# A change to a kernel

A Trainium2 kernel in raw Bass for eight cores. Each change is traced through the code before it is run; then its result is given, and at the end why.

## The inputs

From the reference program:

~~~python
kernel_name = 'mk_prb_d1_jaxref_2048_3200f4'
def setup_inputs(seed: int = 0):
    np.random.seed(seed)
    _w = jnp.asarray
    def _L0_attn_setup():
        import jax, jax.numpy as jnp
        import numpy as np
        D = 2048
        key = jax.random.key(seed)
        ks = jax.random.split(key, 5)
        scale = 1.0 / np.sqrt(D)
        x = jax.random.normal(ks[0], (4, 4096, D), dtype=jnp.float32)
        Wq = jax.random.normal(ks[1], (D, D), dtype=jnp.float32) * scale
        Wk = jax.random.normal(ks[2], (D, D), dtype=jnp.float32) * scale
        Wv = jax.random.normal(ks[3], (D, D), dtype=jnp.float32) * scale
        Wo = jax.random.normal(ks[4], (D, D), dtype=jnp.float32) * scale
        return {'x': x, 'Wq': Wq, 'Wk': Wk, 'Wv': Wv, 'Wo': Wo}
    _L0_attn_in = _L0_attn_setup()
    def _L0_ffn_setup():
        import jax, jax.numpy as jnp
        import numpy as np
        EPS = 1e-08
        def _quantize(w):
            gamma = jnp.mean(jnp.abs(w))
            return jnp.clip(jnp.round(w / (gamma + EPS)), -1.0, 1.0)
        def _bitlinear(x, w):
            return jnp.matmul(x, _quantize(w).T)
        key = jax.random.key(seed)
        k1, k2, k3, k4 = jax.random.split(key, 4)
        d, h = (2048, 5632)
        x = jax.random.normal(k1, (4, 2048, d), dtype=jnp.float32)
        w1 = jax.random.normal(k2, (h, d), dtype=jnp.float32)
        w2 = jax.random.normal(k3, (h, d), dtype=jnp.float32)
        w3 = jax.random.normal(k4, (d, h), dtype=jnp.float32)
        return {'x': x, 'w1': w1, 'w2': w2, 'w3': w3}
    _L0_ffn_in = _L0_ffn_setup()
    _d = {
        "L0_attn_x": _L0_attn_in["x"],
        "L0_attn_Wq": _L0_attn_in["Wq"],
        "L0_attn_Wk": _L0_attn_in["Wk"],
        "L0_attn_Wv": _L0_attn_in["Wv"],
        "L0_attn_Wo": _L0_attn_in["Wo"],
        "L0_ffn_w1": _L0_ffn_in["w1"],
        "L0_ffn_w2": _L0_ffn_in["w2"],
        "L0_ffn_w3": _L0_ffn_in["w3"],
    }
    _x0 = _d["L0_attn_x"]
    _d["L0_attn_x"] = jax.random.normal(jax.random.fold_in(jax.random.key(seed), 1), (4, 8192, 2048), dtype=_x0.dtype)
    del _x0
    return _d
~~~

## The kernel

This version passes the check below. Parts that the changes do not touch are left out, as marked.

~~~python
import numpy as np
import ml_dtypes
from contextlib import ExitStack
import concourse.bass as bass
import concourse.mybir as mybir
from concourse.bass_utils import run_bass_kernel_spmd
F32 = mybir.dt.float32
BF16 = mybir.dt.bfloat16
F16 = mybir.dt.float16
FP8 = mybir.dt.float8e4
AF = mybir.ActivationFunctionType
ALU = mybir.AluOpType
AX = mybir.AxisListType.X
D = 2048
HH = 5632
NB = 4
SEQ = 8192
T = 4096
G = 4
GT = 1024
NSUB = 8
EC = 16
HC = 44
NP = HC // 2
NT = T // 128
FG = 8
FT = 512
DENOM = float(np.float32(np.sqrt(np.float32(2048.0))) / np.float32(8192.0))
N_EL = float(HH * D)
GRAM = [(i, c) for i in range(EC - 1, -1, -1) for c in range(i // 4 + 1)]
PASSES = len(GRAM) // 8
PROD = [(0, 0, 0), (1, 5, 5), (2, 4, 4), (3, 2, 1), (0, 1, 2), (2, 6, 3), (3, 3, 6)]
STOP = (1, 4, 5, 6)
SIDE = [("cast", w, b) for w in (2, 1, 0) for b in range(EC)]
# ... lines 35 to 44 left out
S_HALF = len(SIDE)
SIDE += [("cast", 3, b) for b in range(EC // 2, EC)] + [("tern", 2, b) for b in range(NP, HC)]
NS = len(SIDE)
POS_Z, POS_A, POS_F, POS_O = 4, 20, 20 + 3 * G * EC, 20 + 3 * G * EC + 3 * NP
POS_END = POS_O + 7
A_FIN = 22
J_FIN = 4
def side_until(pos):
# ... lines 53 to 56 left out
    if pos < POS_F:
# ... lines 58 to 60 left out
        return S_ABS12 + -(-(S_T12 - S_ABS12) * (a - 3 * A_FIN - 3) // (3 * (G * EC - 1 - A_FIN)))
    if pos < POS_O:
        j = pos - POS_F + 1
        if j <= 3 * J_FIN + 3:
            return min(S_ABS3, S_T12 + -(-(S_ABS3 - S_T12) * j // (3 * J_FIN)))
        return S_ABS3 + -(-(S_HALF - S_ABS3) * (j - 3 * J_FIN - 3) // (3 * (NP - 1 - J_FIN)))
    return S_HALF + -(-(NS - S_HALF) * (pos - POS_O + 1) // 7)
def side_at(pos):
    return range(side_until(pos - 1) if pos else 0, side_until(pos))
def is_act(j):
    return SIDE[j][0] != "tern"
ACT_NO = [sum(is_act(i) for i in range(j)) for j in range(NS + 1)]
CAST_NO = [sum(SIDE[i][0] == "cast" for i in range(j)) for j in range(NS + 1)]
TERN_NO = [sum(SIDE[i][0] == "tern" for i in range(j)) for j in range(NS + 1)]
N12 = 2 * NP
WO_E = [(0, 3), (3, 6), (6, 9), (9, 12), (12, 14), (14, 16)]
O_UNITS = [("w3", k, u) for k in range(4) for u in range(2)] + [("wo", k, 0) for k in range(6)]
O_UNITS += [("w3", k, u) for k in range(4, 7) for u in range(2)]
NO = len(O_UNITS)
UPG = N12 + 2 * NO
WT = 4
O_END = {0: 2, 1: 4, 2: 6, 3: 8, "wo": 14, 4: 16, 5: 18, 6: 20}
J_A, J_F = side_until(POS_A - 1) + 3, side_until(POS_F - 1) - 3
SLOT, SLOT_NO, SLOT_PREV = [], [], []
for j in range(NS):
    free = [s for s in range(4 if J_A <= j < J_F else 3)]
    used = {s: max([i for i in range(j) if SLOT[i] == s], default=-1) for s in free}
    s = min(free, key=lambda k: used[k])
    SLOT_NO.append(SLOT.count(s) + 1)
    SLOT.append(s)
    SLOT_PREV.append(used[s])
def build_nc():
    nc = bass.Bass("TRN2", target_bir_lowering=False)
    xin = nc.dram_tensor("xin", [T, D], F32, kind="ExternalInput").ap()
    xprev = nc.dram_tensor("xprev", [T, D], F32, kind="ExternalInput").ap()
    wq_b = nc.dram_tensor("wq_b", [EC, 128, D], F32, kind="ExternalInput").ap()
    wk_b = nc.dram_tensor("wk_b", [EC, 128, D], F32, kind="ExternalInput").ap()
    wk_n = nc.dram_tensor("wk_n", [EC, 128, D], F32, kind="ExternalInput").ap()
    wv_b = nc.dram_tensor("wv_b", [EC, 128, D], F32, kind="ExternalInput").ap()
    wo_b = nc.dram_tensor("wo_b", [EC, 128, D], F32, kind="ExternalInput").ap()
    w1_b = nc.dram_tensor("w1_b", [HC, 128, D], F32, kind="ExternalInput").ap()
    w2_b = nc.dram_tensor("w2_b", [HC, 128, D], F32, kind="ExternalInput").ap()
    w3_b = nc.dram_tensor("w3_b", [HC, 128, D], F32, kind="ExternalInput").ap()
    eye_bi = nc.dram_tensor("eye_bi", [128, 128], BF16, kind="ExternalInput").ap()
    out = nc.dram_tensor("out", [T, D], F32, kind="ExternalOutput").ap()
    s_wqkv = nc.dram_tensor("s_wqkv", [3, EC, 128, D], BF16, kind="Internal").ap()
    s_wo = nc.dram_tensor("s_wo", [2, 128, EC * 1024], BF16, kind="Internal").ap()
    s_w12 = nc.dram_tensor("s_w12", [NP, 2, 128, 7 * 1024], FP8, kind="Internal").ap()
    s_w3 = nc.dram_tensor("s_w3", [2, 7, 2, 128, 11 * 512], FP8, kind="Internal").ap()
    s_xnT = nc.dram_tensor("s_xnT", [G, 128, EC * GT], F16, kind="Internal").ap()
    s_vh = nc.dram_tensor("s_vh", [G, 128, EC * GT], BF16, kind="Internal").ap()
    cast_src = [wq_b, wk_b, wv_b, wo_b]
    tern_src = [w1_b, w2_b, w3_b]
    MAP = 16512
    K = 1024
    def at(name, cols, dt, off):
        return nc.alloc_sbuf_tensor_at(name, [128, cols], dt, offset=MAP + off)
    sr = [at(f"sr{i}", D, F32, (169 * K + i * 8 * K) if i < 3 else 160 * K) for i in range(4)]
    slow = at("slow", D, FP8, 193 * K)
    sco = [at(f"sco{i}", D, BF16, 195 * K + i * 4 * K) for i in range(2)]
    sto = [at(f"sto{i}", 7 * 1024, FP8, 100 * K + i * 7 * K) for i in range(2)]
    sto3 = [at(f"sto3{i}", 7 * 512, FP8, 56 * K + i * 3584) for i in range(2)]
    xn = [at(f"xn{n}", D, F16, n * 4 * K) for n in range(NT)]
    gl_off = [sum(k // 4 + 1 for k in range(i)) * 512 for i in range(EC + 1)]
    gl = at("gl", gl_off[EC], BF16, 128 * K)
    gu_off = [sum(3 - k // 4 for k in range(i)) * 512 for i in range(EC + 1)]
    gu = at("gu", gu_off[EC], BF16, 64 * K)
    wvr = [at(f"wvr{i}", D, BF16, 88 * K + i * 4 * K) for i in range(3)]
    wkn = [at(f"wkn{i}", D, F32, 100 * K + i * 8 * K) for i in range(2)]
    xp = [at(f"xp{i}", D, F32, 128 * K + i * 8 * K) for i in range(5)] + sr[:3]
    xf = [at(f"xf{i}", D, F32, i * 8 * K) for i in range(3)]
    xt = [at(f"xt{i}", D, F16, 24 * K + i * 4 * K) for i in range(2)]
    sones = at("sones", GT, BF16, 203 * K)
    xnT = [at("xnT0", EC * GT, F16, 32 * K), at("xnT1", EC * GT, F16, 128 * K)]
    wr = [at(f"wr{i}", D, BF16, (116 * K + i * 4 * K) if i < 3 else (88 * K + (i - 3) * 4 * K))
          for i in range(6)]
    qb = [at(f"qb{i}", GT, BF16, 64 * K + i * 2 * K) for i in range(2)]
    kb = [at(f"kb{i}", GT, BF16, 68 * K + i * 2 * K) for i in range(2)]
    kvb = at("kvb", GT, F32, 72 * K)
    kvt = at("kvt", GT, F32, 76 * K)
    vhr = [at(f"vhr{i}", GT, BF16, 80 * K + i * 2 * K) for i in range(3)]
    X = at("X", 7 * 2048, F16, 0)
    wt = [at(f"wt{i}", 7 * 1024, FP8, 28 * K + i * 7 * K) for i in range(WT)]
    wtb = [at(f"wtb{i}", 3 * 1024, BF16, 28 * K + i * 7 * K) for i in range(WT)]
    HS = NP * 256
# ... lines 146 to 156 left out
    S = 205 * K
# ... lines 158 to 163 left out
    tall = at("tall", 4, F32, S + 1664)
    tneg = at("tneg", 4, F32, S + 1696)
    epst = at("epst", 1, F32, S + 1728)
    stats = [at(f"stats{i}", 24, F32, S + 1760 + i * 96) for i in range(2)]
# ... lines 168 to 171 left out
    def hs(place, j):
        t, p = (hidA, place) if place < 4 else (hidB, place - 4)
        return t[:, p * HS + j * 256:p * HS + (j + 1) * 256]
    def f2t(r, i):
        return (s1[0], s5[0], u2[0], s7[0]) if i == 0 else ob[r > 0]
    with ExitStack() as ctx:
        e = ctx.enter_context
        psA = e(nc.psum_tensor("psA", [128, 2048], F32))
        psB = e(nc.psum_tensor("psB", [128, 2048], F32))
        psX = [psA, psB]
        def bank(b):
            return psX[b // 4][:, (b % 4) * 512:(b % 4 + 1) * 512]
        def sem(name):
            return e(nc.semaphore(name))
        def sems(name, n):
            return [sem(f"{name}{i}") for i in range(n)]
        eye_ld = sem("eye_ld")
        xp_ld, xm_ld = sems("xp_ld", 8), sems("xm_ld", 3)
        wv_ld, wkn_ld = sems("wv_ld", 3), sems("wkn_ld", 2)
        sd_ld, sc_st = sems("sd_ld", 4), sems("sc_st", 2)
        st_st, st3_st = sems("st_st", 2), sems("st3_st", 2)
        wr_ld = sems("wr_ld", 6)
        xnT_st, vh_st = sems("xnT_st", 2), sems("vh_st", 3)
        X_ld, vhat_ld = sem("X_ld"), sem("vhat_ld")
        wt_ld, xr_ld, out_st = sems("wt_ld", WT), sems("xr_ld", 8), sems("out_st", 8)
        consts = sem("consts")
        ln_stat, ln_aggr, ln_rec, ln_nb = sem("ln_stat"), sem("ln_aggr"), sem("ln_rec"), sem("ln_nb")
        gram_evD, mir_evD = sem("gram_evD"), sem("mir_evD")
        z_ev, carry0 = sem("z_ev"), sem("carry0")
        t_low, side_d, t_sum = sem("t_low"), sem("side_d"), sem("t_sum")
        fin_sum, fin_t = sem("fin_sum"), sem("fin_t")
        kv_mul, kv_scan, kv_car, vh = sem("kv_mul"), sem("kv_scan"), sem("kv_car"), sem("vh")
        x_sum = sem("x_sum")
        f_u2, f_v22, f_c22, f_c12, f_c21 = [sem(n) for n in ("f_u2", "f_v22", "f_c22", "f_c12", "f_c21")]
        hid11, hid_w, h_sum = sem("hid11"), sem("hid_w"), sem("h_sum")
        o_u2, o_u7, o_v22, o_x = sem("o_u2"), sem("o_u7"), sem("o_v22"), sem("o_x")
        out_sum = sem("out_sum")
        ln_std, ln_norm = sem("ln_std"), sem("ln_norm")
        side_a = sem("side_a")
        gram_evA, mir_evA, tp_ev = sem("gram_evA"), sem("mir_evA"), sem("tp_ev")
        q_cp, k_cp = sem("q_cp"), sem("k_cp")
        f_s1, f_s5, f_s7, f_sg11, f_sg = sem("f_s1"), sem("f_s5"), sem("f_s7"), sem("f_sg11"), sem("f_sg")
        o_s1, o_s5 = sem("o_s1"), sem("o_s5")
        gram_mm, mir_mm, z_mm, tp_mm = sem("gram_mm"), sem("mir_mm"), sem("z_mm"), sem("tp_mm")
        w_mm, fin_mm, f_mm, o_mm = sem("w_mm"), sem("fin_mm"), sem("f_mm"), sem("o_mm")
        def unit_used(q, n):
            g, k = n // UPG, n % UPG
            if k < N12:
                q.wait_ge(f_mm, 7 * (g * NP + k // 2 + 1))
            else:
                q.wait_ge(o_mm, g * 2 * NO + k - N12 + 1)
        def side_done(q, j):
            if is_act(j):
                q.wait_ge(side_a, ACT_NO[j] + 1)
            else:
                q.wait_ge(side_d, TERN_NO[j] + 1)
        def cast_stored(q, k):
            q.wait_ge(sc_st[k % 2], 16 * (k // 2 + 1))
        def casts_stored(q, k):
            cast_stored(q, k)
            cast_stored(q, k - 1)
        def sync_program(q):
            def x_load(n):
                if n >= 3:
                    q.wait_ge(ln_norm, NT + n - 2)
                q.dma_start(out=xf[n % 3][:], in_=xin[n * 128:(n + 1) * 128, :]).then_inc(xm_ld[n % 3], 16)
            def wv_load(ec):
                cast_stored(q, ec)
                if ec >= 3:
                    q.wait_ge(z_mm, 4 * (ec - 2))
                q.dma_start(out=wvr[ec % 3][:], in_=s_wqkv[2, ec]).then_inc(wv_ld[ec % 3], 16)
            def wkn_load(ec):
                if ec >= 2:
                    q.wait_ge(z_ev, 4 * (ec - 1))
                q.dma_start(out=wkn[ec % 2][:], in_=wk_n[ec]).then_inc(wkn_ld[ec % 2], 16)
            def w_load(a, pi):
                ec, i = a % EC, 3 * a + pi
                if i >= 6:
                    q.wait_ge(w_mm, i - 5)
                elif i >= 3:
                    q.wait_ge(z_mm, 4 * EC)
                if a < EC:
                    if pi == 0:
                        cast_stored(q, 2 * EC + ec)
                    elif pi == 1:
                        cast_stored(q, EC + ec)
                q.dma_start(out=wr[i % 6][:], in_=s_wqkv[pi, ec]).then_inc(wr_ld[i % 6], 16)
            def vh_store(a):
                q.wait_ge(vh, a + 1)
                q.dma_start(out=s_vh[a // EC][:, (a % EC) * GT:(a % EC + 1) * GT],
                            in_=vhr[a % 3][:]).then_inc(vh_st[a % 3], 16)
            def X_load(g):
                src = s_xnT[g // 2].rearrange("p (d t) -> p d t", d=EC)
                for place in range(4):
                    dh, th = place // 2, place % 2
                    t0 = (g % 2) * FT + th * 256
                    q.dma_start(out=X[:, place * 2048:(place + 1) * 2048].rearrange("p (d t) -> p d t", d=8),
                                in_=src[:, 8 * dh:8 * dh + 8, t0:t0 + 256]).then_inc(X_ld, 16)
            def vhat_load(g):
                q.dma_start(out=vhat[:].rearrange("p (e t) -> p e t", e=EC),
                            in_=s_vh[g // 2].rearrange("p (e t) -> p e t", e=EC)[:, :, (g % 2) * FT:(g % 2 + 1) * FT]
                            ).then_inc(vhat_ld, 16)
            def xr_load(r):
                g, p = r // 2, r % 2
                for i in range(2):
                    for b in range(4):
                        row = g * FT + (b // 2) * 256 + i * 128
                        col = p * 1024 + (b % 2) * 512
                        if r:
                            q.wait_ge(out_st[4 * i + b], 16 * r)
                        q.dma_start(out=xr[r > 0][i][b][:], in_=xin[row:row + 128, col:col + 512]
                                    ).then_inc(xr_ld[4 * i + b], 16)
# ... lines 284 to 328 left out
            for a in range(G * EC):
                v = EC + a
                if a % EC == 0:
                    g = a // EC
                    q.wait_ge(tp_ev, 2 * NSUB * (g + 1))
                    for i in range(4):
                        q.dma_start(out=s_xnT[g][:, i * 4 * GT:(i + 1) * 4 * GT],
                                    in_=xnT[g % 2][:, i * 4 * GT:(i + 1) * 4 * GT]).then_inc(xnT_st[g % 2], 16)
                if a + 1 < G * EC:
                    for pi in range(3):
# ... lines 339 to 352 left out
            for g in range(FG):
                for n in range(g * UPG + (0 if g else WT), g * UPG + N12):
                    unit_load(n)
                for p in range(2):
# ... lines 357 to 359 left out
                    if p == 0:
# ... lines 361 to 364 left out
                        vhat_load(g)
                    if g == 0 and p == 1:
                        side_done(q, NS - 1)
                        q.wait_ge(side_a, ACT_NO[NS])
                    xr_load(2 * g + p)
                    for n in range(n0 + 4, n0 + 8):
                        unit_load(n)
                    if p == 1 and g + 1 < FG:
                        if g == 0:
                            q.wait_ge(xnT_st[1], 2 * 64)
# ... lines 375 to 377 left out
        def tensor_program(q):
            def gram_mms(p, u, n):
                i, c = GRAM[8 * p + u]
                w = 512 if c < i // 4 else (i % 4 + 1) * 128
                return q.matmul(bank(u)[:, 0:w], xn[n][:, i * 128:(i + 1) * 128],
                                xn[n][:, c * 512:c * 512 + w], start=(n == 0), stop=(n == NT - 1))
            def transposes(v):
                n, h = v // 2, v % 2
                q.wait_ge(ln_norm, NT + n + 1)
                if v:
                    q.wait_ge(tp_ev, v)
                for k in range(8):
                    c = 8 * h + k
                    ins = q.matmul(psB[:, 1024 + k * 128:1152 + k * 128], xt[n % 2][:, c * 128:(c + 1) * 128],
                                   eyeB[:], start=True, stop=True)
                ins.then_inc(tp_mm, 1)
            def project(ps, off, w, x):
                for d in range(16):
                    for h in range(2):
                        ins = q.matmul(ps[:, off + h * 512:off + (h + 1) * 512],
                                       w[:, d * 128:(d + 1) * 128],
                                       x[:, d * GT + h * 512:d * GT + (h + 1) * 512],
                                       start=(d == 0), stop=(d == 15))
                return ins
            q.wait_ge(eye_ld, 16)
            q.wait_ge(consts, 3)
            for p in range(PASSES):
                for n in range(NT - 4):
                    if p == 0:
                        q.wait_ge(ln_norm, n + 1)
                    for u in range(8):
                        if p and n == 0:
                            q.wait_ge((gram_evA, gram_evD)[u % 2], 4 * (p - 1) + u // 2 + 1)
                        gram_mms(p, u, n)
                if p == 0:
# ... lines 413 to 443 left out
            for a in range(G * EC):
# ... lines 445 to 468 left out
                if a == A_FIN:
                    q.wait_ge(fin_t, 2)
            for g in range(FG):
                last = (g + 1) * NP
                q.wait_ge(x_sum, 4 * (g + 1))
                for j in range(NP):
# ... lines 475 to 495 left out
                    for k, (b, pa, pb) in enumerate(PROD):
# ... lines 497 to 506 left out
                        elif k == 3:
# ... lines 508 to 511 left out
                            if n == J_FIN:
                                q.wait_ge(fin_t, 4)
                        elif k == 4:
                            q.wait_ge(f_s1, n + 1)
# ... lines 516 to 528 left out
                for p in range(2):
                    r = 2 * g + p
                    for o, (what, k, u) in enumerate(O_UNITS):
# ... lines 532 to 565 left out
                        else:
                            e0, e1 = WO_E[k]
                            if k == 0 and p == 0:
                                q.wait_ge(vhat_ld, 16 * (g + 1))
                            for b in (0, 2, 1, 3):
# ... lines 571 to 580 left out
                                for ee in range(e0, e1):
                                    for i in range(2):
                                        t0 = ee * FT + th * 256 + i * 128
                                        w0 = (ee - e0) * 1024 + c * 512
                                        ins = q.matmul(bank(4 * i + b), vhat[:, t0:t0 + 128],
                                                       wtb[n % WT][:, w0:w0 + 512],
                                                       start=(b == 1 and ee == 0),
                                                       stop=(b == 1 and ee == EC - 1),
                                                       skip_group_check=True)
                        ins.then_inc(o_mm, 1)
        def vector_program(q):
            def ln_stats(n):
                i = n - NT
                src = xp[n % 8] if n < NT else xf[i % 3]
                if n < NT:
                    q.wait_ge(xp_ld[n % 8], 16 * (n // 8 + 1))
                else:
                    q.wait_ge(xm_ld[i % 3], 16 * (i // 3 + 1))
                if n >= 2:
                    q.wait_ge(ln_aggr, n - 1)
                for j in range(4):
                    q.bn_stats(stats[n % 2][:, j * 6:(j + 1) * 6],
                               src[:, j * 512:(j + 1) * 512]).then_inc(ln_stat, 1)
                q.wait_ge(ln_stat, 4 * (n + 1))
                if n >= 2:
                    q.wait_ge(ln_nb, n - 1)
                    q.wait_ge(ln_std, n - 1)
                q.bn_aggr(mv[n % 2][:], stats[n % 2][:]).then_inc(ln_aggr, 1)
            def ln_scale(n):
                q.wait_ge(ln_std, n + 1)
                if n >= 2:
                    q.wait_ge(ln_norm, n - 1)
                q.reciprocal(rs[n % 2][:], sd[n % 2][:]).then_inc(ln_rec, 1)
                q.wait_ge(ln_rec, n + 1)
                q.tensor_scalar(nb[n % 2][:], mv[n % 2][:, 0:1], rs[n % 2][:], -1.0,
                                ALU.mult, ALU.mult).then_inc(ln_nb, 1)
            def ternary(j):
                _, m, b = SIDE[j]
                d = TERN_NO[j]
                q.wait_ge(sd_ld[SLOT[j]], 16 * SLOT_NO[j])
                if d == 0:
                    q.wait_ge(fin_t, 2)
                    q.wait_ge(z_ev, 4 * EC)
                if m == 2 and b == 0:
                    q.wait_ge(fin_t, 4)
                    q.wait_ge(w_mm, 3 * 3 * EC)
                    q.wait_ge(xnT_st[0], 2 * 64)
                if d:
                    q.wait_ge(side_d, d)
                q.tensor_scalar(slow[:], sr[SLOT[j]][:], tneg[:, m:m + 1], None, ALU.is_lt,
                                saturate=False).then_inc(t_low, 1)
                q.wait_ge(t_low, d + 1)
                if m < 2:
                    tile = 2 * (b // 2) + m
                    w = sto[tile % 2]
                    dst = w[:, (b % 2) * 2048:(b % 2 + 1) * 2048]
                    if b % 2 == 0 and tile >= 2:
                        q.wait_ge(st_st[tile % 2], 16 * (tile // 2))
                else:
                    tile = N12 + b
                    w = sto3[b % 2]
                    dst = w[:, 0:2048]
                    if b >= 2:
                        q.wait_ge(st3_st[b % 2], 16 * (b // 2))
                q.scalar_tensor_tensor(dst, sr[SLOT[j]][:], tall[:, m:m + 1], slow[:],
                                       ALU.is_gt, ALU.subtract, saturate=False).then_inc(side_d, 1)
                if m < 2 and b % 2 == 0:
                    return
                q.wait_ge(side_d, d + 1)
                s = [w[:, k * len_:(k + 1) * len_] for len_ in (1024 if m < 2 else 512,) for k in range(7)]
                if m < 2:
                    q.tensor_tensor(s[4], s[2], s[3], ALU.add, saturate=False).then_inc(t_sum, 1)
                    q.wait_ge(t_sum, 4 * tile + 1)
                    q.tensor_tensor(s[5], s[4], s[0], ALU.subtract, saturate=False).then_inc(t_sum, 1)
                    q.tensor_tensor(s[2], s[0], s[2], ALU.subtract, saturate=False).then_inc(t_sum, 1)
                    q.wait_ge(t_sum, 4 * tile + 2)
                    q.tensor_tensor(s[6], s[1], s[5], ALU.subtract, saturate=False).then_inc(t_sum, 1)
                else:
                    q.tensor_tensor(s[4], s[1], s[0], ALU.subtract, saturate=False).then_inc(t_sum, 1)
                    q.wait_ge(t_sum, 4 * tile + 1)
                    q.tensor_tensor(s[5], s[3], s[4], ALU.subtract, saturate=False).then_inc(t_sum, 1)
                    q.tensor_tensor(s[1], s[3], s[1], ALU.subtract, saturate=False).then_inc(t_sum, 1)
                    q.wait_ge(t_sum, 4 * tile + 2)
                    q.tensor_tensor(s[6], s[2], s[5], ALU.subtract, saturate=False).then_inc(t_sum, 1)
            def side(pos):
                for j in side_at(pos):
                    if not is_act(j):
                        ternary(j)
            def thresholds(m0, m1, src):
                q.tensor_scalar(tall[:, m0:m1], src, 0.5 / N_EL, 0.5e-8, ALU.mult,
                                ALU.add).then_inc(fin_t, 1)
                q.wait_ge(fin_t, 1 if m0 == 0 else 3)
                q.tensor_scalar(tneg[:, m0:m1], tall[:, m0:m1], -1.0, None, ALU.mult).then_inc(fin_t, 1)
            def X_sums(g):
                s = [X[:, k * 2048:(k + 1) * 2048] for k in range(7)]
                q.wait_ge(X_ld, 64 * (g + 1))
                q.tensor_tensor(s[4], s[1], s[0], ALU.subtract).then_inc(x_sum, 1)
                q.wait_ge(x_sum, 4 * g + 1)
                q.tensor_tensor(s[5], s[3], s[4], ALU.subtract).then_inc(x_sum, 1)
                q.tensor_tensor(s[1], s[3], s[1], ALU.subtract).then_inc(x_sum, 1)
                q.wait_ge(x_sum, 4 * g + 2)
                q.tensor_tensor(s[6], s[2], s[5], ALU.subtract).then_inc(x_sum, 1)
# ... lines 683 to 691 left out
                q.wait_ge(h_sum, 4 * n + 1)
                q.tensor_tensor(hs(5, j), hs(4, j), hs(0, j), ALU.subtract).then_inc(h_sum, 1)
                q.tensor_tensor(hs(2, j), hs(0, j), hs(2, j), ALU.subtract).then_inc(h_sum, 1)
                q.wait_ge(h_sum, 4 * n + 2)
                q.tensor_tensor(hs(6, j), hs(1, j), hs(5, j), ALU.subtract).then_inc(h_sum, 1)
            def two(ap):
                return ap.rearrange("p (m t) -> p m t", m=2)
            q.memset(onesF[:], 1.0).then_inc(consts, 1)
            q.memset(epst[:], 1e-5).then_inc(consts, 1)
            q.memset(sones[:], 1.0).then_inc(consts, 1)
            for n in range(NT):
                ln_stats(n)
                if n:
                    ln_scale(n - 1)
            ln_scale(NT - 1)
            for p in range(PASSES):
                for u in range(1, 8, 2):
                    i, c = GRAM[8 * p + u]
                    w = 512 if c < i // 4 else (i % 4 + 1) * 128
# ... lines 711 to 722 left out
            ln_stats(NT)
            ln_scale(NT)
            for ec in range(EC):
                if ec % 2:
                    ln_stats(NT + (ec + 1) // 2)
                    ln_scale(NT + (ec + 1) // 2)
                q.wait_ge(wkn_ld[ec % 2], 16 * (ec // 2 + 1))
                for c in range(4):
                    z = 4 * ec + c
                    q.wait_ge(z_mm, z + 1)
                    q.scalar_tensor_tensor(wkn[ec % 2][:, c * 512:(c + 1) * 512], bank(z % 6), 1.0,
                                           wkn[ec % 2][:, c * 512:(c + 1) * 512], ALU.mult, ALU.mult,
                                           accum_out=kvs[:, z:z + 1]).then_inc(z_ev, 1)
            q.wait_ge(z_ev, 4 * EC)
            q.tensor_reduce(carry[:], kvs[:].rearrange("p (e c) -> p e c", c=4), AX, ALU.add).then_inc(carry0, 1)
            for a in range(G * EC):
                v, ec = EC + a, a % EC
                if a == A_FIN:
                    q.wait_ge(side_a, ACT_NO[S_ABS12])
                    q.tensor_reduce(pgs[:, 0:2], pg[:, 0:2 * HC].rearrange("p (m h) -> p m h", m=2), AX,
                                    ALU.add).then_inc(fin_sum, 1)
                ln = v % 2 and (v + 1) // 2 < NT
                if ln:
                    ln_stats(NT + (v + 1) // 2)
                for k in range(3):
                    side(POS_A + 3 * a + k)
                if ln:
                    ln_scale(NT + (v + 1) // 2)
                if a == A_FIN:
                    q.wait_ge(fin_mm, 1)
                    thresholds(0, 2, psA[:, 0:2])
                if a == 3 * EC + 6:
                    X_sums(0)
                q.wait_ge(w_mm, 3 * a + 3)
                q.wait_ge(k_cp, a + 1)
                if a:
                    q.wait_ge(kv_scan, a)
# ... lines 760 to 764 left out
                else:
                    q.wait_ge(carry0, 1)
                q.tensor_tensor_scan(kvt[:], sones[:], kvb[:], carry[:, ec:ec + 1],
                                     ALU.mult, ALU.add).then_inc(kv_scan, 1)
                q.wait_ge(kv_scan, a + 1)
                q.tensor_copy(carry[:, ec:ec + 1], kvt[:, GT - 1:GT]).then_inc(kv_car, 1)
                q.wait_ge(q_cp, a + 1)
                if a >= 3:
# ... lines 773 to 778 left out
            q.wait_ge(kv_car, G * EC)
            q.wait_ge(side_a, ACT_NO[J_F])
            for g in range(FG):
                for j in range(NP):
                    n = g * NP + j
                    h = n % 2
                    if n == J_FIN:
                        q.wait_ge(side_a, ACT_NO[S_ABS3])
                        q.tensor_reduce(pgs[:, 2:3], pg[:, 2 * HC:3 * HC], AX, ALU.add).then_inc(fin_sum, 1)
                        q.wait_ge(fin_mm, 2)
# ... lines 789 to 813 left out
                    if g == 0:
                        for k in range(3):
                            side(POS_F + 3 * j + k)
                hidden_rest(g * NP + NP - 1)
                for p in range(2):
                    r = 2 * g + p
                    x = xr[r > 0]
                    if r == 1:
                        q.wait_ge(side_d, TERN_NO[NS])
                        q.wait_ge(side_a, ACT_NO[NS])
                    q.wait_ge(o_mm, NO * r + O_END[1])
                    for i in range(2):
                        t = f2t(r, i)
                        q.wait_ge(o_s1, 2 * r + i + 1)
                        q.tensor_tensor(t[2][:], bank(4 * i + 1), t[0][:], ALU.add).then_inc(o_u2, 1)
                    for i in range(2):
                        t = f2t(r, i)
                        q.wait_ge(o_u2, 2 * r + i + 1)
                        for b in (1, 2):
                            q.wait_ge(xr_ld[4 * i + b], 16 * (r + 1))
# ... lines 834 to 840 left out
                        q.wait_ge(o_s5, 2 * r + i + 1)
                        q.wait_ge(o_u7, 2 * r + i + 1)
                        q.tensor_tensor(t[3][:], t[3][:], t[1][:], ALU.add).then_inc(o_v22, 1)
                    for i in range(2):
                        t = f2t(r, i)
                        q.wait_ge(o_v22, 2 * r + i + 1)
                        q.wait_ge(xr_ld[4 * i + 3], 16 * (r + 1))
                        q.tensor_tensor(x[i][3][:], x[i][3][:], t[3][:], ALU.add).then_inc(o_x, 1)
                    if r == 0:
                        for k in range(4):
                            side(POS_O + k)
                    q.wait_ge(o_x, 6 * (r + 1))
                    for what, b, bk in (("wo", 3, 1), (4, 0, 0), (5, 1, 2), (6, 2, 3)):
                        q.wait_ge(o_mm, NO * r + O_END[what])
                        for i in range(2):
                            q.wait_ge(xr_ld[4 * i + b], 16 * (r + 1))
                            q.tensor_tensor(x[i][b][:], bank(4 * i + bk), x[i][b][:], ALU.add).then_inc(out_sum, 1)
                        if r == 0 and what != 6:
                            side(POS_O + {"wo": 4, 4: 5, 5: 6}[what])
                        if p == 1 and what == 5 and g + 1 < FG:
                            X_sums(g + 1)
        def scalar_program(q):
            def ln_root(n):
                q.wait_ge(ln_aggr, n + 1)
                if n >= 2:
                    q.wait_ge(ln_rec, n - 1)
                q.activation(sd[n % 2][:], mv[n % 2][:, 1:2], AF.Sqrt, bias=epst[:]).then_inc(ln_std, 1)
            def ln_apply(n):
                i = n - NT
# ... lines 870 to 872 left out
                else:
                    dst, src = xt[n % 2], xf[i % 3]
                    if i < 2:
                        q.wait_ge(gram_mm, 8 * PASSES)
                    else:
                        q.wait_ge(tp_mm, 2 * i - 2)
                q.activation(dst[:], src[:], AF.Identity, bias=nb[n % 2][:],
                             scale=rs[n % 2][:]).then_inc(ln_norm, 1)
            def side(pos):
                for j in side_at(pos):
                    what, m, b = SIDE[j]
                    if what == "tern":
                        continue
                    q.wait_ge(sd_ld[SLOT[j]], 16 * SLOT_NO[j])
                    if what == "cast":
                        k = CAST_NO[j]
                        if k >= 2:
                            q.wait_ge(sc_st[k % 2], 16 * (k // 2))
                        q.copy(sco[k % 2][:], sr[SLOT[j]][:]).then_inc(side_a, 1)
                    else:
                        q.activation(sr[SLOT[j]][:], sr[SLOT[j]][:], AF.Abs,
                                     accum_out=pg[:, m * HC + b:m * HC + b + 1]).then_inc(side_a, 1)
            def tp_evict(v):
                n, h = v // 2, v % 2
                g = n // NSUB
                q.wait_ge(tp_mm, v + 1)
                if g >= 2 and n % NSUB == 0 and h == 0:
                    q.wait_ge(xnT_st[g % 2], 64 * (g // 2))
                q.copy(xnT[g % 2][:].rearrange("p (c s) -> p c s", c=EC)[:, 8 * h:8 * h + 8,
                                                                         (n % NSUB) * 128:(n % NSUB + 1) * 128],
                       psB[:, 1024:2048].rearrange("p (c s) -> p c s", c=8)).then_inc(tp_ev, 1)
            def sigmoid_rest(n):
                q.wait_ge(f_c22, n + 1)
                q.wait_ge(f_c12, n + 1)
                q.wait_ge(f_c21, n + 1)
                if n:
                    q.wait_ge(hid_w, n)
                q.activation(sg[:], cc[:, 0:768], AF.Sigmoid).then_inc(f_sg, 1)
            q.wait_ge(consts, 3)
            for n in range(NT):
                ln_root(n)
                if n:
                    ln_apply(n - 1)
            ln_apply(NT - 1)
            for p in range(PASSES):
                if p:
                    side(p - 1)
                for u in range(0, 8, 2):
                    i, c = GRAM[8 * p + u]
# ... lines 922 to 935 left out
            for ec in range(EC):
                if ec % 2:
                    ln_root(NT + (ec + 1) // 2)
                side(POS_Z + ec)
                tp_evict(ec)
                if ec % 2:
                    ln_apply(NT + (ec + 1) // 2)
            for a in range(G * EC):
                v = EC + a
                ln = v % 2 and (v + 1) // 2 < NT
                if ln:
                    ln_root(NT + (v + 1) // 2)
                side(POS_A + 3 * a)
                q.wait_ge(w_mm, 3 * a + 1)
                if a >= 2:
                    q.wait_ge(vh, a - 1)
                q.activation(qb[a % 2][:], psA[:, 0:1024], AF.Copy, scale=DENOM).then_inc(q_cp, 1)
                side(POS_A + 3 * a + 1)
                q.wait_ge(w_mm, 3 * a + 2)
                if a >= 2:
                    q.wait_ge(kv_mul, a - 1)
                q.copy(kb[a % 2][:], psA[:, 1024:2048]).then_inc(k_cp, 1)
                if v < 2 * NT:
                    tp_evict(v)
                if ln:
                    ln_apply(NT + (v + 1) // 2)
                side(POS_A + 3 * a + 2)
            for g in range(FG):
                for j in range(NP):
                    n = g * NP + j
                    h = n % 2
                    q.wait_ge(f_mm, 7 * n + 1)
                    if n >= 2:
                        q.wait_ge(f_u2, n - 1)
                    elif n == 0:
                        q.wait_ge(side_d, TERN_NO[J_F])
                    if g and j < 2:
                        q.wait_ge(o_u2, 4 * g)
                    q.copy(s1[h][:], bank(4 * h)).then_inc(f_s1, 1)
                    if g == 0:
                        side(POS_F + 3 * j)
                    q.wait_ge(f_mm, 7 * n + 3)
                    if n >= 2:
                        q.wait_ge(f_v22, n - 1)
                    if g and j < 2:
                        q.wait_ge(o_x, 12 * g)
                    q.copy(s5[h][:], bank(4 * h + 2)).then_inc(f_s5, 1)
                    if j:
                        sigmoid_rest(n - 1)
                    q.wait_ge(f_mm, 7 * n + 4)
                    if n >= 2:
                        q.wait_ge(f_c22, n - 1)
                    q.copy(s7[h][:], bank(4 * h + 3)).then_inc(f_s7, 1)
                    if g == 0:
                        side(POS_F + 3 * j + 1)
                    q.wait_ge(f_mm, 7 * n + 5)
                    if n >= 2:
                        q.wait_ge(hid11, n - 1)
                    q.activation(sg11[h][:], bank(4 * h)[:, 0:256], AF.Sigmoid).then_inc(f_sg11, 1)
                    if g == 0:
                        side(POS_F + 3 * j + 2)
                sigmoid_rest(g * NP + NP - 1)
                for p in range(2):
                    r = 2 * g + p
                    if r == 0:
                        for k in range(7):
                            side(POS_O + k)
                    if r == 1:
                        q.wait_ge(side_d, TERN_NO[NS])
                    q.wait_ge(o_mm, NO * r + O_END[0])
                    for i in range(2):
                        if p:
                            q.wait_ge(o_u2, 2 * r - 1 + i)
                        elif i == 0:
                            q.wait_ge(f_u2, (g + 1) * NP)
                        elif r:
                            q.wait_ge(o_u2, 2 * r)
                        q.copy(f2t(r, i)[0][:], bank(4 * i)).then_inc(o_s1, 1)
                    q.wait_ge(o_mm, NO * r + O_END[2])
                    for i in range(2):
                        if p:
                            q.wait_ge(o_v22, 2 * r - 1 + i)
                        elif i == 0:
                            q.wait_ge(f_c22, (g + 1) * NP)
                        elif r:
                            q.wait_ge(o_v22, 2 * r)
                        q.copy(f2t(r, i)[1][:], bank(4 * i + 2)).then_inc(o_s5, 1)
                    for k, b in enumerate((3, 0, 1, 2)):
                        for i in range(2):
                            row = g * FT + (b // 2) * 256 + i * 128
                            col = p * 1024 + (b % 2) * 512
                            q.wait_ge(out_sum, 8 * r + 2 * k + i + 1)
                            q.dma_start(out=out[row:row + 128, col:col + 512],
                                        in_=xr[r > 0][i][b][:]).then_inc(out_st[4 * i + b], 16)
            for sl in range(8):
                q.wait_ge(out_st[sl], 16 * 2 * FG)
        def gpsimd_program(q):
            def sd_load(j):
                what, m, b = SIDE[j]
                if j < 3:
                    q.wait_ge(ln_norm, NT - 2 + j)
                elif SLOT_PREV[j] < 0:
                    q.wait_ge(z_mm, 4 * EC)
                else:
                    side_done(q, SLOT_PREV[j])
                src = cast_src[m][b] if what == "cast" else tern_src[m][b]
                q.dma_start(out=sr[SLOT[j]][:], in_=src).then_inc(sd_ld[SLOT[j]], 16)
            def loads_behind(j):
                nonlocal loaded
                while loaded < NS and SLOT_PREV[loaded] <= j:
                    sd_load(loaded)
                    loaded += 1
# ... lines 1048 to 1050 left out
            for j in range(NS):
# ... lines 1052 to 1054 left out
                if what == "cast":
                    k = CAST_NO[j]
                    side_done(q, j)
                    dst = s_wqkv[m, b] if m < 3 else s_wo[b // 8][:, (b % 8) * 2048:(b % 8 + 1) * 2048]
                    q.dma_start(out=dst, in_=sco[k % 2][:]).then_inc(sc_st[k % 2], 16)
                    loads_behind(j)
                elif what == "tern" and m < 2 and b % 2:
                    tile = 2 * (b // 2) + m
                    q.wait_ge(t_sum, 4 * (tile + 1))
                    q.dma_start(out=s_w12[b // 2, m], in_=sto[tile % 2][:]).then_inc(st_st[tile % 2], 16)
                elif what == "tern" and m == 2:
                    p, jj = b // NP, b % NP
                    q.wait_ge(t_sum, 4 * (N12 + b + 1))
                    q.dma_start(out=s_w3[p, :, jj // 11, :, (jj % 11) * 512:(jj % 11 + 1) * 512].rearrange("s p n -> p s n"),
                                in_=sto3[b % 2][:].rearrange("p (s n) -> p s n", s=7)).then_inc(st3_st[b % 2], 16)
        with nc.Block() as block:
            @block.sync
            def _(q):
                sync_program(q)
            @block.tensor
            def _(q):
                tensor_program(q)
            @block.vector
            def _(q):
                vector_program(q)
            @block.scalar
            def _(q):
                scalar_program(q)
            @block.gpsimd
            def _(q):
                gpsimd_program(q)
    return nc
_NC_CACHE = [None]
# ... lines 1088 to 1097 left out
    def blk_sq(W):
        return np.ascontiguousarray(
            W.reshape(16, 128, 16, 128).transpose(0, 3, 2, 1).reshape(16, 128, 2048))
    def blk_out(W, R):
        return np.ascontiguousarray(
            W.reshape(2, 1024, R, 2, 128).transpose(0, 2, 4, 3, 1).reshape(2 * R, 128, 2048))
    def blk_h(W, R):
        return np.ascontiguousarray(
            W.reshape(R, 128, 16, 128).transpose(0, 3, 2, 1).reshape(R, 128, 2048))
# ... lines 1107 to 1135 left out
~~~

## The check

Each version is built for the chip and then run in the instruction-level simulator with its race detector on. The run must end, and the outputs must be finite and agree with the reference within bounds. A version can fail by a data race, a semaphore race, a deadlock, NaN or inf, wrong values, a read of memory that it has not written, or a refusal by the build. The simulator fills memory that was never written with NaN and refuses most reads of bytes that still belong to an earlier tile.

## Change 1, to the kernel above

~~~diff
--- before.py
+++ after.py
@@ -116,8 +116,8 @@
     def at(name, cols, dt, off):
         return nc.alloc_sbuf_tensor_at(name, [128, cols], dt, offset=MAP + off)
     sr = [at(f"sr{i}", D, F32, (169 * K + i * 8 * K) if i < 3 else 160 * K) for i in range(4)]
-    slow = at("slow", D, FP8, 193 * K)
-    sco = [at(f"sco{i}", D, BF16, 195 * K + i * 4 * K) for i in range(2)]
+    slow = at("slow", D, BF16, 193 * K)
+    sco = [at(f"sco{i}", D, BF16, 197 * K + i * 4 * K) for i in range(2)]
     sto = [at(f"sto{i}", 7 * 1024, FP8, 100 * K + i * 7 * K) for i in range(2)]
     sto3 = [at(f"sto3{i}", 7 * 512, FP8, 56 * K + i * 3584) for i in range(2)]
     xn = [at(f"xn{n}", D, F16, n * 4 * K) for n in range(NT)]
@@ -130,7 +130,7 @@
     xp = [at(f"xp{i}", D, F32, 128 * K + i * 8 * K) for i in range(5)] + sr[:3]
     xf = [at(f"xf{i}", D, F32, i * 8 * K) for i in range(3)]
     xt = [at(f"xt{i}", D, F16, 24 * K + i * 4 * K) for i in range(2)]
-    sones = at("sones", GT, BF16, 203 * K)
+    sones = at("sones", GT, BF16, 86 * K)
     xnT = [at("xnT0", EC * GT, F16, 32 * K), at("xnT1", EC * GT, F16, 128 * K)]
     wr = [at(f"wr{i}", D, BF16, (116 * K + i * 4 * K) if i < 3 else (88 * K + (i - 3) * 4 * K))
           for i in range(6)]
@@ -198,7 +198,7 @@
         ln_stat, ln_aggr, ln_rec, ln_nb = sem("ln_stat"), sem("ln_aggr"), sem("ln_rec"), sem("ln_nb")
         gram_evD, mir_evD = sem("gram_evD"), sem("mir_evD")
         z_ev, carry0 = sem("z_ev"), sem("carry0")
-        t_low, side_d, t_sum = sem("t_low"), sem("side_d"), sem("t_sum")
+        side_d, t_sum = sem("side_d"), sem("t_sum")
         fin_sum, fin_t = sem("fin_sum"), sem("fin_t")
         kv_mul, kv_scan, kv_car, vh = sem("kv_mul"), sem("kv_scan"), sem("kv_car"), sem("vh")
         x_sum = sem("x_sum")
@@ -207,7 +207,7 @@
         o_u2, o_u7, o_v22, o_x = sem("o_u2"), sem("o_u7"), sem("o_v22"), sem("o_x")
         out_sum = sem("out_sum")
         ln_std, ln_norm = sem("ln_std"), sem("ln_norm")
-        side_a = sem("side_a")
+        side_a, t_below, t_low = sem("side_a"), sem("t_below"), sem("t_low")
         gram_evA, mir_evA, tp_ev = sem("gram_evA"), sem("mir_evA"), sem("tp_ev")
         q_cp, k_cp = sem("q_cp"), sem("k_cp")
         f_s1, f_s5, f_s7, f_sg11, f_sg = sem("f_s1"), sem("f_s5"), sem("f_s7"), sem("f_sg11"), sem("f_sg")
@@ -400,7 +400,7 @@
                                        start=(d == 0), stop=(d == 15))
                 return ins
             q.wait_ge(eye_ld, 16)
-            q.wait_ge(consts, 3)
+            q.wait_ge(consts, 2)
             for p in range(PASSES):
                 for n in range(NT - 4):
                     if p == 0:
@@ -625,10 +625,6 @@
                     q.wait_ge(fin_t, 4)
                     q.wait_ge(w_mm, 3 * 3 * EC)
                     q.wait_ge(xnT_st[0], 2 * 64)
-                if d:
-                    q.wait_ge(side_d, d)
-                q.tensor_scalar(slow[:], sr[SLOT[j]][:], tneg[:, m:m + 1], None, ALU.is_lt,
-                                saturate=False).then_inc(t_low, 1)
                 q.wait_ge(t_low, d + 1)
                 if m < 2:
                     tile = 2 * (b // 2) + m
@@ -698,7 +694,6 @@
                 return ap.rearrange("p (m t) -> p m t", m=2)
             q.memset(onesF[:], 1.0).then_inc(consts, 1)
             q.memset(epst[:], 1e-5).then_inc(consts, 1)
-            q.memset(sones[:], 1.0).then_inc(consts, 1)
             for n in range(NT):
                 ln_stats(n)
                 if n:
@@ -734,6 +729,8 @@
                                            wkn[ec % 2][:, c * 512:(c + 1) * 512], ALU.mult, ALU.mult,
                                            accum_out=kvs[:, z:z + 1]).then_inc(z_ev, 1)
             q.wait_ge(z_ev, 4 * EC)
+            q.memset(sones[:], 1.0).then_inc(consts, 1)
+            q.wait_ge(consts, 3)
             q.tensor_reduce(carry[:], kvs[:].rearrange("p (e c) -> p e c", c=4), AX, ALU.add).then_inc(carry0, 1)
             for a in range(G * EC):
                 v, ec = EC + a, a % EC
@@ -744,10 +741,10 @@
                 ln = v % 2 and (v + 1) // 2 < NT
                 if ln:
                     ln_stats(NT + (v + 1) // 2)
+                if ln:
+                    ln_scale(NT + (v + 1) // 2)
                 for k in range(3):
                     side(POS_A + 3 * a + k)
-                if ln:
-                    ln_scale(NT + (v + 1) // 2)
                 if a == A_FIN:
                     q.wait_ge(fin_mm, 1)
                     thresholds(0, 2, psA[:, 0:2])
@@ -821,6 +818,9 @@
                     if r == 1:
                         q.wait_ge(side_d, TERN_NO[NS])
                         q.wait_ge(side_a, ACT_NO[NS])
+                    if r == 0:
+                        side(POS_O)
+                        side(POS_O + 1)
                     q.wait_ge(o_mm, NO * r + O_END[1])
                     for i in range(2):
                         t = f2t(r, i)
@@ -847,8 +847,8 @@
                         q.wait_ge(xr_ld[4 * i + 3], 16 * (r + 1))
                         q.tensor_tensor(x[i][3][:], x[i][3][:], t[3][:], ALU.add).then_inc(o_x, 1)
                     if r == 0:
-                        for k in range(4):
-                            side(POS_O + k)
+                        side(POS_O + 2)
+                        side(POS_O + 3)
                     q.wait_ge(o_x, 6 * (r + 1))
                     for what, b, bk in (("wo", 3, 1), (4, 0, 0), (5, 1, 2), (6, 2, 3)):
                         q.wait_ge(o_mm, NO * r + O_END[what])
@@ -881,9 +881,17 @@
             def side(pos):
                 for j in side_at(pos):
                     what, m, b = SIDE[j]
+                    q.wait_ge(sd_ld[SLOT[j]], 16 * SLOT_NO[j])
                     if what == "tern":
+                        d = TERN_NO[j]
+                        q.wait_ge(fin_t, 2 if m < 2 else 4)
+                        if d:
+                            q.wait_ge(side_d, d)
+                        q.activation(slow[:], sr[SLOT[j]][:], AF.Relu, bias=tneg[:, m:m + 1],
+                                     scale=-1.0).then_inc(t_below, 1)
+                        q.wait_ge(t_below, d + 1)
+                        q.activation(slow[:], slow[:], AF.Sign).then_inc(t_low, 1)
                         continue
-                    q.wait_ge(sd_ld[SLOT[j]], 16 * SLOT_NO[j])
                     if what == "cast":
                         k = CAST_NO[j]
                         if k >= 2:
@@ -908,7 +916,7 @@
                 if n:
                     q.wait_ge(hid_w, n)
                 q.activation(sg[:], cc[:, 0:768], AF.Sigmoid).then_inc(f_sg, 1)
-            q.wait_ge(consts, 3)
+            q.wait_ge(consts, 2)
             for n in range(NT):
                 ln_root(n)
                 if n:
@@ -972,8 +980,6 @@
                     if g and j < 2:
                         q.wait_ge(o_u2, 4 * g)
                     q.copy(s1[h][:], bank(4 * h)).then_inc(f_s1, 1)
-                    if g == 0:
-                        side(POS_F + 3 * j)
                     q.wait_ge(f_mm, 7 * n + 3)
                     if n >= 2:
                         q.wait_ge(f_v22, n - 1)
@@ -986,20 +992,19 @@
                     if n >= 2:
                         q.wait_ge(f_c22, n - 1)
                     q.copy(s7[h][:], bank(4 * h + 3)).then_inc(f_s7, 1)
-                    if g == 0:
-                        side(POS_F + 3 * j + 1)
                     q.wait_ge(f_mm, 7 * n + 5)
                     if n >= 2:
                         q.wait_ge(hid11, n - 1)
                     q.activation(sg11[h][:], bank(4 * h)[:, 0:256], AF.Sigmoid).then_inc(f_sg11, 1)
                     if g == 0:
-                        side(POS_F + 3 * j + 2)
+                        for k in range(3):
+                            side(POS_F + 3 * j + k)
                 sigmoid_rest(g * NP + NP - 1)
                 for p in range(2):
                     r = 2 * g + p
                     if r == 0:
-                        for k in range(7):
-                            side(POS_O + k)
+                        side(POS_O)
+                        side(POS_O + 1)
                     if r == 1:
                         q.wait_ge(side_d, TERN_NO[NS])
                     q.wait_ge(o_mm, NO * r + O_END[0])
@@ -1020,7 +1025,12 @@
                         elif r:
                             q.wait_ge(o_v22, 2 * r)
                         q.copy(f2t(r, i)[1][:], bank(4 * i + 2)).then_inc(o_s5, 1)
+                    if r == 0:
+                        side(POS_O + 2)
+                        side(POS_O + 3)
                     for k, b in enumerate((3, 0, 1, 2)):
+                        if r == 0 and k:
+                            side(POS_O + 3 + k)
                         for i in range(2):
                             row = g * FT + (b // 2) * 256 + i * 128
                             col = p * 1024 + (b % 2) * 512
~~~

### Trace

1. Hunks in order.
- `slow` becomes BF16 (4 KiB at 193K) and `sco` moves to 197K.
- `sones` moves from 203K to 86K.
- `t_low` is redeclared, and `t_below` is new.
- Tensor waits `consts` 2, and so does Scalar.
- `ternary` loses its `tensor_scalar` and its `side_d` wait.
- The `sones` memset moves after the Z phase, with `consts` 3 waited there.
- `ln_scale` moves ahead of the A-phase sides.
- Vector's O sides are spread as 0,1 / 2,3 / 4 / 5 / 6.
- Scalar `side` gains Relu and Sign for "tern" entries.
- Scalar's F sides move to the end of the trip, and its O sides are spread.

2. Space. `slow` takes 2048 × 2 = 4096 bytes, 193K to 197K. `sco` takes 197K–201K and 201K–205K, and `S = 205 * K` follows. `sr[2]` covers 185K–193K, so it ends where `slow` begins. The three together fill exactly what old `slow`, `sco` and `sones` filled. Nothing printed overlaps them. Lines 146 to 156 are left out and may place F-phase tiles.

3. `sones` at 86K–88K. Who else holds those bytes? `gu` has 4·(3+2+1+0)·512 = 12288 bf16 elements, 24 KiB, 64K to 88K, so its tail is exactly there. `xn[21]` (84K–88K) is older still. `vhr` ends at 80K + 6K = 86K, and `wvr[0]` starts at 88K. The memset follows `q.wait_ge(z_ev, 4 * EC)`. Each `z_ev` increment follows `q.wait_ge(z_mm, z + 1)`, so all 64 Z products, the readers of `gu`, are complete. First reader: `tensor_tensor_scan(kvt[:], sones[:], ...)`, after `q.wait_ge(consts, 3)`. Written before read, on the same engine with a completion wait.

4. `consts`. Can 2 be met by the wrong increments? Vector raises it twice at the start, in order, for `onesF` and `epst`. The third increment waits for Z, which lies behind both engines' `consts` waits. Neither engine reads `sones`. The 2 can mean only the first two memsets.

5. Data order on `slow`, first tern, d = 0. Scalar waits `sd_ld`, then `fin_t` 2. Vector's `thresholds(0, 2, ...)` raises `fin_t` to 1 for `tall` and to 2 for `tneg`, so both columns exist. Relu writes `slow`, `t_below` reaches 1, the wait for 1 passes, Sign rewrites `slow`, and `t_low` reaches 1. Vector waits `t_low` 1, reads `slow` and `sr`, and `side_d` reaches 1. At d = 1 Scalar waits `side_d` 1 before Relu overwrites `slow`. The pattern repeats to the last d, so neither write-after-read nor read-after-write is open. For m = 2 the wait is `fin_t` 4, which covers column 2.

6. Slot reuse. Does `sd_load` overwrite an `sr` slot that Scalar still reads? `side_done` for a tern waits `side_d`, which comes after `t_low`, which comes after Relu through `t_below`. Closed by that chain. `ACT_NO` excludes terns, and the tern branch does not touch `side_a`, so its counts stand.

7. Removed waits. The removed `side_d` d wait on Vector is implied by `t_low` d+1, since Scalar waits `side_d` d before it. The later `q.wait_ge(side_d, d + 1)` still guards the sums. The `sto` and `sto3` waits remain on Vector, the only writer of those tiles.

8. Values. Relu computes relu(−x + tneg) with tneg = −threshold. It is positive exactly when x < −threshold; the Trainium skill's ScalarE page gives the affine as one fused multiply-add with a single rounding, so the sign is not lost. The bf16 exponent range keeps a small positive difference positive. Sign gives 1 or 0, as `is_lt` did. The subtraction gives 1, 0 or −1 in FP8. A bf16 `in1` beside an fp32 `in0` is an SBUF operand pair starting at partition 0. The bias is an fp32 [128,1] slice. The operands are legal.

9. A-phase cycles. Vector's trip a now waits for Scalar's sides up to 3a+2. Those sit behind `q_cp`, `k_cp`, `tp_evict(v)` and, on odd v, `ln_apply`. Does any of these need Vector work after its sides? `q_cp` needs `vh` a−1 and `k_cp` needs `kv_mul` a−1, both from trip a−2. `ln_apply` needs `ln_nb`, which `ln_scale` now raises before the sides. With the old order, this would have been a cycle. `ln_scale` needs `ln_std` from `ln_root` at the top of Scalar's trip a. `tp_evict` needs `tp_mm`, whose transposes need an `ln_norm` from an earlier trip; their place in the tensor loop is left out.

10. First tern position. At Vector's a = 22 the sides run before `thresholds`. `side_until` yields `S_ABS12` where `a - 3 * A_FIN - 3` is 0, so terns start at trip 23 (the assignment of that local `a` is left out). The old Vector `ternary` with d = 0 also waited for `fin_t` 2 on its own queue, so this placing is consistent. Last trip 63: sides 189 to 191 run on both queues in the same order.

11. F phase. Vector's sides close trip j, and Scalar's now close it too. Before them Scalar has issued s1, s5, `sigmoid_rest(n - 1)`, s7 and sg11 for n. A Scalar tern waits on Vector's preceding tern, so Vector must reach its sides with only those results. The printed `hidden_rest(g * NP + NP - 1)` after the loop shows the hidden work lagging one trip, matching `sigmoid_rest(n - 1)`. Lines 789 to 813 are left out. Conversely Scalar's trip n needs `f_u2`, `f_v22`, `f_c22` and `hid11` only to n−1, plus sigmoid inputs of n−1, all from earlier Vector trips.

12. `J_FIN` = 4. `S_ABS3` is reached at j = 12, position POS_F + 11, the last side of trip 3. Scalar therefore raises `side_a` at the end of trip 3, needing `f_mm` of trip 3 only. Vector waits at the top of trip 4 and Tensor at k = 3 of trip 4. The sides after `S_ABS3`, the terns of w3 among them, come from position POS_F + 15, trip 5, after `fin_t` 4.

13. O phase, r = 0. Scalar: sides 0,1; s1; s5; sides 2,3; out_sum 1,2; side 4; out_sum 3,4; side 5; out_sum 5,6; side 6; out_sum 7,8. Vector: sides 0,1; u2; v22; x; sides 2,3; wo; side 4; unit 4; side 5; unit 5; side 6; unit 6. Between Scalar's stops Vector needs only the `o_s1` and `o_s5` already issued; `3 + k` gives 4, 5, 6, matching Vector's map. All seven positions are served on both. No cycle. The first-half w3 tiles are stored by then: at POS_O − 1 the formula gives 51/51, that is `S_HALF`.

14. At r = 1 the reused `ob[1]` and `xr[1]` wait for `side_d` `TERN_NO[NS]`, which follows the last use of `slow` by both engines. No PSUM access was added by the diff.

15. Weighing. No fault was found in the printed lines. The riskiest new access is Scalar's write of `slow` against Vector's read, closed by `q.wait_ge(side_d, d)` and `q.wait_ge(t_low, d + 1)`. Next is the cross-engine cycle in A, closed by the moved `ln_scale`. Remaining doubt lies in left-out placements and waits. The forecast is that the version passes.

Verdict before the run: it passes the check (chance of passing: 86 in 100).

### Result

The version passed the check. It also gave the right result on a Trainium2 chip.

## Why change 1 passed

A near version deadlocked:

~~~text
DeadlockException: Deadlock detected!
simulate(): machine quiescent with 5 timeline(s) still parked — deadlock:
  Core 0: ACT waits for DVE, DVE waits for ACT.
  Core 0: ACT is stuck at I-50963 (EventSemaphore, just before kernel.py:879): ln_nb (Sem164) is 52 and must be >= 53. DVE I-42646 (TensorScalarPtr, kernel.py:615) would add 1, but comes 6 instructions after I-42640, where DVE is stuck; 11 more instructions would add to it.
[cut]
~~~

From that version to this one:

~~~diff
--- before.py
+++ after.py
@@ -742,8 +742,8 @@
                 if ln:
                     ln_stats(NT + (v + 1) // 2)
+                if ln:
+                    ln_scale(NT + (v + 1) // 2)
                 for k in range(3):
                     side(POS_A + 3 * a + k)
-                if ln:
-                    ln_scale(NT + (v + 1) // 2)
                 if a == A_FIN:
                     q.wait_ge(fin_mm, 1)
~~~

The riskiest place is the handshake in phase A. Scalar now runs Relu and Sign for each tern, and Vector's `ternary` holds at `q.wait_ge(t_low, d + 1)`. Scalar's last side, `side(POS_A + 3 * a + 2)`, comes after `ln_apply`, which needs `ln_nb` from Vector's `ln_scale`. The moved `ln_scale` now precedes the sides, so Vector supplies `ln_nb` before it can hold.

The near version had `ln_scale` after them. Its message has ACT lacking `ln_nb` 53, which is `ln_apply(52)`: 52 = 32 + 20, so v = 39 and a = 23, the first trip that can hold terns. DVE's adding instruction comes 6 after the one where it is stuck. DVE's semaphore is not named; likely it is `t_low` in the third side, which Scalar reaches only after `ln_apply`. The distance fits: one `scalar_tensor_tensor`, then the five instructions of `ln_scale`. The 11 further additions are tiles 53 to 63.

The rule comes from the code and the message: each queue issues in order, so a wait must not precede the increment that the other queue needs first. The bytes of `slow` are kept by `q.wait_ge(side_d, d)` and `t_low`.

The trace in hindsight. Step 9 decided it: it said that the old order "would have been a cycle", and the near version's run shows that; step 10 placed the first terns at trip 23, which agrees with the message's 53; trip 22 has no `ln_scale`, so the message alone does not exclude terns there.

Step 13's "stored by then" is not shown by 51/51, which gives only scheduled sides; the DMA is elsewhere. Steps 2, 9, 10 and 11 lean on left-out lines, and step 3's account of who reads `gu` does too. The pass settles for the simulator the doubts about placement, `tp_evict` and `hidden_rest`, and the chip's right result was reported separately. No second fault was named.

To carry over. When work that one in-order queue did alone is split across two queues with waits both ways, list for each trip what each queue issues before its new wait, and check that the other queue, up to the increment that meets this wait, needs nothing issued after it.
